# A change to a kernel

A Trainium2 kernel in raw Bass. Each change is traced through the code before it is run; then its result is given, and at the end why.

## The inputs

The reference program's inputs, by name, type and shape:

~~~text
x: float32 [32, 32, 256]
ctx_1024: float32 [32, 257, 256]
mask_1x1xSxS2_fk1: float32 [1, 1, 32, 257]
L0_xattn_Wq: float32 [256, 256]
L0_xattn_bq: float32 [256]
L0_xattn_Wk: float32 [256, 256]
L0_xattn_bk: float32 [256]
L0_xattn_Wv: float32 [256, 256]
L0_xattn_bv: float32 [256]
L0_xattn_Wo: float32 [256, 256]
L0_xattn_bo: float32 [256]
L0_attn_Wqkv: float32 [256, 768]
L0_attn_conv_w: float32 [256, 16, 4]
L0_attn_conv_b: float32 [256]
L0_attn_null_k: float32 [1, 1, 256]
L0_attn_null_v: float32 [1, 1, 256]
L0_attn_W_out: float32 [256, 256]
L0_attn_b_out: float32 [256]
L0_ffn_router_w: float32 [8, 256]
L0_ffn_w1: float32 [8, 1024, 256]
L0_ffn_b1: float32 [8, 1024]
L0_ffn_w2: float32 [8, 256, 1024]
L0_ffn_b2: float32 [8, 256]
L1_xattn_Wq: float32 [256, 256]
L1_xattn_Wk: float32 [256, 256]
L1_xattn_Wv: float32 [256, 256]
L1_xattn_Wo: float32 [256, 256]
L1_xattn_q_norm_w: float32 [16]
L1_xattn_k_norm_w: float32 [16]
L1_ffn_w_gate: float32 [256, 8]
L1_ffn_w1: float32 [8, 256, 512]
L1_ffn_w3: float32 [8, 256, 512]
L1_ffn_w2: float32 [8, 512, 256]
~~~

## The kernel

This version passes the check below. Parts that the changes do not touch are left out, as marked.

~~~python
from contextlib import ExitStack
import concourse.bass as bass
import numpy as np
from concourse import mybir
F32 = mybir.dt.float32
U32 = mybir.dt.uint32
I32 = mybir.dt.int32
ALU = mybir.AluOpType
ACT = mybir.ActivationFunctionType
AX_X = mybir.AxisListType.X
P = 128
B, T, D = 32, 32, 256
S = 257
NH, HD = 16, 16
KC = D // P
NT = B * T // P
QB = P // T
# ... lines 18 to 21 left out
TOK = B * T
E_ = 8
H0, H1 = 1024, 512
TOPK = 2
EB = 4
NTILE = (TOPK * TOK + E_ * (P - 1)) // P
ROUNDS = -(-NTILE // EB)
LAST = NTILE - (ROUNDS - 1) * EB
assert LAST > 1
CF = 4
NKEY = T // CF + 1
# ... lines 33 to 37 left out
C_CS, C_BD, C_KEEP, C_EVEN, C_RQ, C_RK = 178, 1202, 1458, 1586, 1588, 1620
C_IOTA = C_RK + 32 * (KW2 + 1)
C_TRI, C_ONES = C_IOTA + E_, C_IOTA + E_ + P
C_THR = C_ONES + P
C_TILE = C_THR + NT
# ... lines 43 to 49 stand in the diff
NVEC = 14
def shape_constants():
    c = np.zeros((P, NCONST), np.float32)
    p = np.arange(P)
    c[:, C_IDENT:C_IDENT + P] = np.eye(P)
# ... lines 55 to 60 stand in the diff
    d = np.arange(D)
    turn = (np.outer(d, d) % D) * (2 * np.pi / D)
    cs = np.concatenate([np.cos(turn), np.sin(turn)], 1).reshape(KC, P, 2 * D)
    c[:, C_CS:C_CS + KC * 2 * D] = cs.transpose(1, 0, 2).reshape(P, -1)
    turn = (np.outer(p % T, p % T) % T) * (2 * np.pi / T)
    mine = (p[:, None] // T == p[None] // T)
    c[:, C_BD:C_BD + P] = np.cos(turn) * mine
    c[:, C_BD + P:C_BD + 2 * P] = -np.sin(turn) * mine
    q = (p % T)[:, None]
    c[:, C_KEEP:C_KEEP + P] = (p[:, None] // T == p[None] // T) & (p[:, None] <= p[None])
    def rope(pos, theta):
        freqs = np.float32(theta) ** (-np.arange(0, HD, 2, dtype=np.float32) / np.float32(HD))
        ang = pos.astype(np.float32)[:, None] * freqs[None]
        return np.concatenate([np.cos(ang), np.cos(ang), -np.sin(ang), np.sin(ang)], 1) * HD ** 0.5
    c[:, C_RQ:C_RQ + 32] = rope(p % T, 32.0)
# ... lines 76 to 101 left out
def perceiver_block(nc, io, out):
    ctx = ExitStack()
    with ctx:
        def sb(name, shape, dt=F32):
            return ctx.enter_context(nc.sbuf_tensor(name, shape, dt))
# ... lines 107 to 111 left out
        const = sb("const", [P, NCONST])
        vec = sb("vec", [P, NVEC])
        ident = const[:, C_IDENT:C_IDENT + P]
        x = sb("x", [P, NT, D])
        xn = sb("xn", [P, NT, D])
# ... lines 117 to 141 left out
            def take(self, *shape):
                n = int(np.prod(shape))
                v = arena[:, self.at:self.at + n]
                self.at += n
                assert self.at <= 26000, self.at
                if len(shape) == 1:
                    return v
                names = "abcd"[:len(shape)]
                return v.rearrange(f"p ({' '.join(names)}) -> p {' '.join(names)}",
                                   **{m: s for m, s in zip(names, shape)})
# ... lines 152 to 166 left out
        zeroed = sem("zeroed")
        blank = sem("blank")
        gathered = [sem(f"gathered{h}") for h in range(2)]
# ... lines 170 to 179 left out
        xs = [Signals(sem, f"cross{l}_") for l in range(2)]
        selfs = [Signals(sem, f"self{l}_") for l in range(2)]
        ms = Signals(sem, "experts_")
        OF = [len(range(k, NTILE, EB)) for k in range(EB)]
        ar = Arena()
        ctxb = [ar.take(KC, QS) for _ in range(2)]
        dctx = [ar.take(KC, QB, LASTKEY) for _ in range(2)]
        ktb = [ar.take(KC, S) for _ in range(2)]
        vb = [ar.take(KW2, D) for _ in range(2)]
        kraw = [[ar.take(KW2, D) for _ in range(QB)] for _ in range(2)]
        ksq = [ar.take(KW2, D) for _ in range(2)]
        kn = [ar.take(KW2, D) for _ in range(2)]
        krope = [ar.take(KW2, D) for _ in range(2)]
        ka = ar.take(KW2, D)
        kb = ar.take(KW2, D)
        lraw, lsq = ar.take(D), ar.take(D)
        kss = ar.take(QB * KW2, NH)
        kr = ar.take(QB * KW2, NH)
        lss, lr = ar.take(NH), ar.take(NH)
        assert ar.at < 21024
        probT = [ar.take(KW2, 4, P) for _ in range(2)]
        parts_of = ar.take(P)
# ... lines 202 to 209 stand in the diff
        rowsum = [xsmall[:, 8 + 4 * i:12 + 4 * i] for i in range(2)]
        rcp = [xsmall[:, 16 + 4 * i:20 + 4 * i] for i in range(2)]
        rowmax = [xsmall[:, 24 + 4 * i:28 + 4 * i] for i in range(2)]
        root_v = sb("root_v", [P, NT * NH])
        root_t = sb("root_t", [P, NT * NH])
        root_y = sb("root_y", [P, NT * NH], I32)
        qss = root_t
        qr = sb("qr", [P, NT * NH])
        rope_q = ropew[:, 0:32]
        KEYS_AHEAD = (2, 8)
# ... lines 220 to 226 stand in the diff
            pair = (n + c - k2) // 2 if isinstance(n, int) else it + (k + c - k2) // 2
            return n + c, k2, (j + by) % QB, pair
        def there(n):
            return not isinstance(n, int) or 0 <= n < NT
        def batch(n, j):
# ... lines 232 to 237 left out
        ar = Arena()
        kT = ar.take(KC, TOK)
        vT = ar.take(KC, TOK)
# ... lines 241 to 249 left out
        av = [ar.take(NH, HD) for _ in range(2)]
        avT = [ar.take(KC, P) for _ in range(2)]
        aft = [ar.take(2 * D) for _ in range(2)]
        KG = HG * KQ
        ar = Arena()
        xpad = ar.take(NT, NH, PAD)
        xpadT = ar.take(GH, TOK)
        gram = [[ar.take(GH, P) for _ in range(2)] for _ in range(4)]
        gout = [ar.take(GH, P) for _ in range(2)]
        mixed = [ar.take(NH, HD) for _ in range(2)]
        keep = const[:, C_KEEP:C_KEEP + P]
        ar = Arena()
        HC = (H0 // P, H1 // P)
        EW = (KC * H0 + H0 // P * D, 2 * KC * H1 + H1 // P * D)
        ew = [ar.take(max(EW)) for _ in range(EB)]
# ... lines 265 to 275 stand in the diff
        used = [sb(f"used{i}", [P, 2 * E_]) for i in range(4)]
        more_than = sb("more_than", [P, E_, NT])
        slot_base = sb("place", [P, NT, E_])
        picked = sb("picked", [P, NT, E_])
        slotf = sb("slotf", [P, TOPK, NT])
        slot = sb("slot", [P, TOPK, NT], U32)
# ... lines 282 to 289 stand in the diff
        lg = sb("lg", [P, NT, E_])
        pr = sb("pr", [P, NT, E_])
        top = sb("top", [P, NT, 8])
        topi = sb("topi", [P, NT, 8], U32)
        topf = sb("topf", [P, NT, 8])
        gsm = sb("gsm", [P, 4, NT])
# ... lines 296 to 301 left out
        def _(sp):
            sp.dma_start(x[:, :, :], io["x"].rearrange("(t p) d -> p t d", p=P)).then_inc(x_loaded, 16)
            sp.dma_start(const[:, :], io["const"]).then_inc(const_loaded, 16)
            sp.dma_start(vec[:, :], io["vec"]).then_inc(const_loaded, 16)
            def cross_weights(l):
                for dst, src in ((wq[l], "q"), (wkv[l], "kv"), (wo[l], "o")):
                    sp.dma_start(dst[:, :, :], io[f"w{l}{src}"].rearrange("(c p) n -> p c n", p=P)).then_inc(wx_loaded[l], 16)
            cross_weights(0)
            def load_ctx(l, k, n):
                sp.dma_start(ctxb[k], io["ctxT"].rearrange("(c p) n -> p c n", p=P)[:, :, bass.ds(n * QS, QS)])\
                  .then_inc(xs[l][f"ctx{k}"], 16)
            def cross_loads(l):
                load_ctx(l, 0, 0)
                load_ctx(l, 1, 1)
                if l == 0:
                    for c in range(KC):
                        sp.dma_start(ctxl[:, c, :], io["ctxT"].rearrange("(c p) (b s) -> c p b s", p=P, s=S)[c, :, :, LASTKEY],
                                     allow_slow_non_contiguous=True)\
                          .then_inc(lastkeys_loaded, 16)
                    for h in range(QB):
                        sp.dma_start(negmask[T * h:T * h + T, :], io["mask"]).then_inc(mask_loaded, 16)
                    sp.dma_start(bo_bc[:, :], io["bo"]).then_inc(mask_loaded, 16)
                    sp.dma_start(wqkv[:, :, :], io["wqkv"].rearrange("(c p) n -> p c n", p=P)).then_inc(wa_loaded, 16)
                    sp.dma_start(wout[:, :, :], io["wout"].rearrange("(c p) n -> p c n", p=P)).then_inc(wa_loaded, 16)
# ... lines 326 to 331 stand in the diff
                        sp.wait_ge(xs[l]["dc"], (2 * it + k - 1) * QB)
                        load_ctx(l, k, 2 * it + k)
            def expert_traffic(l):
                q = ms
                base = l * NTILE
                def weights(m, k):
                    e = sp.value_load(tile_expert[0:1, bass.ds(m, 1)], min_val=0, max_val=E_ - 1)
                    sp.dma_start(ew[k][:, 0:EW[l]], io[f"ew{l}"][:, bass.ds(e * EW[l], EW[l])]).then_inc(q[f"w{k}"], 16)
                    if l == 0:
# ... lines 341 to 349 stand in the diff
                sp.wait_ge(scattered, 16 * TOPK * NT * (l + 1))
                for k in range(EB):
# ... lines 352 to 369 stand in the diff
            sp.dma_start(rw1[:, :, :], io["rw1"].rearrange("(c p) n -> p c n", p=P)).then_inc(weights_in, 16)
# ... lines 371 to 381 stand in the diff
        def after(eng, sem, value):
            if not isinstance(value, int) or value > 0:
                eng.wait_ge(sem, value)
        def slots(eng, slot, first, last=None):
            for s in range(first, 0 if last is None else last):
                slot(s // QB, s // QB % 2, s % QB, None)
            if last is not None:
                return
            for k in range(2):
                for j in range(QB):
                    slot(k, k, j, None)
            with eng.Fori(1, NT // 2 - 1) as it:
                for k in range(2):
                    for j in range(QB):
                        slot(2 * it + k, k, j, it)
            for k in range(2):
                for j in range(QB):
                    slot(NT - 2 + k, k, j, None)
# ... lines 400 to 407 left out
        def tiles(eng, body):
            for k in range(EB):
                body(k, k, 0, 2)
            with eng.Fori(1, ROUNDS - 1) as it:
                for k in range(EB):
                    body(EB * it + k, k, it, 2)
            for k in range(LAST):
                body(NTILE - LAST + k, k, ROUNDS - 1, min(2, LAST - 1 - k))
        @block.tensor
        def _(pe):
            mm = nc.tensor.matmul
            def turn_xn(s):
                if s == 0:
                    pe.wait_ge(const_loaded, 32)
                for b in range(4):
                    pe.wait_ge(ln_norm, 8 * s + 2 * b + 2)
# ... lines 424 to 430 stand in the diff
                def last_values():
                    pe.wait_ge(lastkeys_loaded, 16 * KC)
                    for m in range(KC):
# ... lines 434 to 441 left out
                def turn_last_keys():
                    pe.wait_ge(q["lastkeys"], 5)
                    for c in range(KC):
                        ins = nc.tensor.transpose(bank[5][:, c * B:c * B + B], lraw[0:B, c * P:c * P + P], ident[0:B, 0:B])
                    ins.then_inc(q["lastkeys"], 1)
                def emptied_before(n, k, j, w, kind):
                    b = batch(n, j)
                    n2, _, j2, _ = ahead(n, k, j, 0, TURN_AHEAD)
                    n3, _, j3, _ = ahead(n, k, j, 0, KEYS_AHEAD[l])
                    if kind == "values" and there(n3):
                        pe.wait_ge(q["kc"], KW2 * batch(n3, j3) + w + 1)
                    elif kind != "turned" and l == 1 and there(n2):
                        pe.wait_ge(q["tc"], KW2 * batch(n2, j2) + w + 1)
# ... lines 455 to 458 left out
                def keys(n, k, j, it, w):
# ... lines 460 to 472 left out
                def turn_keys(n, k, j, it, w):
# ... lines 474 to 477 left out
                    pe.wait_ge(q["krope"], batch(n2, j2) + 1)
# ... lines 479 to 481 left out
                def values(n, k, j, it, w):
# ... lines 483 to 492 left out
                    pe.wait_ge(q["dc"], batch(n2, j2) + 1)
# ... lines 494 to 528 left out
                def weigh(n, k, j, it):
# ... lines 530 to 544 left out
                    for i in range(4):
                        ins = mm(bank[5][32 * i:32 * i + 32, P:2 * P], rcp[j % 2][:, i:i + 1].to_broadcast([P, 32]), ident,
                                 start=True, stop=True)
                    ins.then_inc(q["pvw"], 1)
                def project(n, k, j):
                    if j != OUT_SLOT or (isinstance(n, int) and n == 0):
                        return
                    output(n - 1, k ^ 1)
# ... lines 553 to 559 stand in the diff
                def second_slot(n, k, j, it):
                    scores(n, k, j, it)
                    turn_keys(n, k, j, it, 0)
                    turn_keys(n, k, j, it, 1)
                    turns(n, k, j, it, 0)
                    keys(n, k, j, it, 0)
                    turns(n, k, j, it, 1)
                    if there(n):
                        project(n, k, j)
                    keys(n, k, j, it, 1)
# ... lines 570 to 572 left out
                def slot(n, k, j, it):
# ... lines 574 to 648 left out
            def self_short():
# ... lines 650 to 684 left out
                def weigh(n):
                    pe.wait_ge(q["ptc"], n + 1)
                    pe.wait_ge(q["vbd"], min(n + 2, NT))
                    for a in range(2 * HG):
                        at, end = HG * HD * a, min(HG * HD * (a + 1), D)
# ... lines 690 to 746 left out
            def self_gram():
# ... lines 748 to 778 left out
                def turn_back(n):
                    pe.wait_ge(q["outc"], n + 1)
# ... lines 781 to 794 left out
            def experts(l, s):
                q = ms
                base = l * NTILE
# ... lines 798 to 821 left out
                def turn(m, k, it):
# ... lines 823 to 826 left out
                    ins.then_inc(q["xst"], 1)
                def hidden(m, k, it):
                    pe.wait_ge(q["xsc"], base + m + 1)
                    pe.wait_ge(q[f"w{k}"], (32 if l == 0 else 16) * (2 * l * OF[k] + it + 1))
                    for half in range(2):
# ... lines 832 to 835 left out
                        for i in range(4):
                            for c in range(KC):
                                at = c * H0 + (4 * half + i) * P if l == 0 else half * KC * H1 + c * H1 + i * P
# ... lines 839 to 841 left out
                def lower(m, k):
                    pe.wait_ge(q["upc"], 2 * base + (2 if l == 0 else 1) * (m + 1))
                    after(pe, q["dnc"], base + m - 1)
                    for i in range(nh):
                        at = EW[l] - nh * D + i * D
                        ins = mm(bank[4 + k % 2][:, 0:D], eh[k % 2][:, i, :], ew[k][:, at:at + D], start=(i == 0), stop=(i == nh - 1))
                    ins.then_inc(q["dnw"], 1)
# ... lines 849 to 874 left out
        def _(act):
# ... lines 876 to 885 left out
            def cross(l, early=False):
# ... lines 887 to 896 left out
                def keys(n, k, j, it, w):
# ... lines 898 to 976 left out
                def slot(n, k, j, it):
# ... lines 978 to 996 left out
                elif early:
                    last_values()
                    act.wait_ge(q["lastkeys"], 2)
                    A(lsq[0:B, :], lraw[0:B, :], ACT.Square).then_inc(q["lastkeys"], 1)
                    slots(act, slot, -KEYS_AHEAD[l], 1 - EARLY)
                else:
                    qsq = outT.rearrange("p c n -> p (c n)").rearrange("p (t d) -> p t d", t=NT)
                    for t in range(NT):
                        act.wait_ge(q["qw"], t + 1)
                        A(qsq[:, t, :], bank[4 + t % 2][:, 0:D], ACT.Square)
                        A(xn[:, t, :], bank[4 + t % 2][:, 0:D], copy).then_inc(q["qc"], 1)
# ... lines 1008 to 1022 left out
            def self_short():
# ... lines 1024 to 1028 left out
                def compressed(kind, c):
                    act.wait_ge(q["cvw"], KC * kind + c + 1)
# ... lines 1031 to 1074 left out
            def self_gram():
# ... lines 1076 to 1089 left out
                def weighed(n):
                    act.wait_ge(q["pvw"], n + 1)
                    after(act, q["backw"], n - 1)
                    A(gout[n % 2].rearrange("p r q -> p (r q)"), bank[2][:, :], copy).then_inc(q["outc"], 1)
# ... lines 1094 to 1102 left out
            def experts(l):
                q = ms
                base = l * NTILE
# ... lines 1106 to 1108 left out
                else:
                    act.wait_ge(routed, ROUTED[l]["less_max"])
                    A(gsm[:, 1, :], gsm[:, 0, :], ACT.Exp).then_inc(gate_exp, 1)
                def body(m, k, it, more=True):
# ... lines 1113 to 1121 left out
                    else:
                        after(act, q["upc"], 2 * base + m - 1)
                        act.wait_ge(q["upw"], 2 * base + 2 * m + 1)
# ... lines 1125 to 1137 left out
        def _(dve):
            V = nc.vector
            own = Tally(ln_own)
            def mine(ins):
                dve.wait_ge(ln_own, own.inc(ins))
            def stats(t):
                return V.bn_stats(ln_stats[:, t, :], x[:, t, :])
            def ln(s):
# ... lines 1146 to 1155 left out
                V.tensor_scalar(ln_ve[:, :], ln_mv[:, :, 1], 1e-5, None, ALU.add).then_inc(ln_var, 1)
                dve.wait_ge(ln_std, s + 1)
                mine(V.reciprocal(ln_rs[:, :], ln_sd[:, :]))
                for t in range(NT):
# ... lines 1160 to 1165 stand in the diff
            def cross(l, early=False):
                q = xs[l]
                def maxima(n, k, j, it, half):
                    n2, k2, j2, pair = ahead(n, k, j, it, 1)
                    if not there(n2):
                        return
                    b2 = batch(n2, j2)
# ... lines 1173 to 1177 left out
                    two = slice(2 * half, 2 * half + 2)
                    if l == 0:
# ... lines 1180 to 1185 left out
                        V.tensor_scalar(negmax[p][:, two], rowmax[p][:, two], -1.0, None, ALU.mult).then_inc(q["negmax"], 1)
# ... lines 1187 to 1189 left out
                def shares(n, k, j, it):
                    if not there(n):
                        return
                    b, p = batch(n, j), j % 2
# ... lines 1194 to 1196 left out
                def turned(n, k, j, it):
                    if not there(n):
                        return
                    b = batch(n, j)
                    dve.wait_ge(q["turnw"], KW2 * b + 2)
                    after(dve, q["pvw"], b - 1)
                    V.tensor_copy(probT[j % 2][:, 1, :, :].rearrange("p i q -> p (i q)"), bank[4][:, :]).then_inc(q["turnc"], 1)
                def merge(n, k, j):
# ... lines 1205 to 1224 stand in the diff
                    xv = x.rearrange("p t d -> p (t d)")[:, bass.ds(n * D, D)]
                    ins = V.tensor_tensor(xv, xv, bank[5][:, 0:D], ALU.add)
                    if isinstance(n, int) and n == NT - 1:
                        ins.then_inc(x_ready, 1)
# ... lines 1229 to 1231 left out
                    V.bn_stats(ln_stats.rearrange("p t s -> p (t s)")[:, bass.ds(n * 6, 6)],
                               x.rearrange("p t d -> p (t d)")[:, bass.ds(n * D, D)])
                def sums(n, k, j, it):
                    n2, k2, j2, pair = ahead(n, k, j, it, SUMS_AHEAD)
                    if not there(n2):
                        return
                    b2 = batch(n2, j2)
# ... lines 1239 to 1241 left out
                    V.tensor_reduce(kss[:, KW2 * j2:KW2 * j2 + KW2, :].rearrange("p w h -> p (w h)"),
                                    ksq[j2 % 2].rearrange("p w (h d) -> p (w h) d", d=HD), AX_X, ALU.add).then_inc(q["ss"], 1)
# ... lines 1244 to 1253 left out
                def norm(n, k, j, it):
                    n2, k2, j2, pair = ahead(n, k, j, it, NORM_AHEAD)
                    if not there(n2):
                        return
                    b2 = batch(n2, j2)
                    after(dve, q["krope"], b2 - 1)
                    dve.wait_ge(q["kc"], KW2 * b2 + KW2)
                    V.tensor_tensor(kn[j2 % 2].rearrange("p w (h d) -> p (w h) d", d=HD),
                                    kraw[k2][j2].rearrange("p w (h d) -> p (w h) d", d=HD),
                                    kr[:, KW2 * j2:KW2 * j2 + KW2, :].rearrange("p w h -> p (w h)").unsqueeze(2)
                                    .to_broadcast([P, KW2 * NH, HD]), ALU.mult).then_inc(q["kn"], 1)
# ... lines 1265 to 1275 left out
                def queries(half, step):
# ... lines 1277 to 1283 left out
                    if step == 1:
                        dve.wait_ge(q["qc"], 4 * half + 4)
                        mine(V.tensor_reduce(qss[:, 0:nh], h3(q1), AX_X, ALU.add))
                        inv_root(qr[:, 0:nh], qss[:, 0:nh], nh, mine)
                    elif step == 2:
                        mine(V.tensor_tensor(h3(q0), h3(q0), qr[:, 0:nh].unsqueeze(2).to_broadcast([P, nh, HD]), ALU.mult))
                        dve.wait_ge(q["rw"], 1)
                        mine(V.tensor_tensor(h3(q1), h3(q0), bc(rope_q[:, 0:HD], HD), ALU.mult))
                    else:
                        if half:
                            dve.wait_ge(q["qrope"], 1)
                        V.tensor_tensor(h3(q2)[:, :, 0:8], h3(q0)[:, :, 8:16], bc(rope_q[:, HD:HD + 8], 8), ALU.mult)
                        mine(V.tensor_tensor(h3(q2)[:, :, 8:16], h3(q0)[:, :, 0:8], bc(rope_q[:, HD + 8:2 * HD], 8), ALU.mult))
                        V.tensor_tensor(q0, q1, q2, ALU.add).then_inc(q["qrope"], 1)
                def second_slot(n, k, j, it):
# ... lines 1299 to 1306 stand in the diff
                    shares(n, k, j, it)
                    maxima(n, k, j, it, 1)
                    if j == OUT_SLOT and there(n) and not (isinstance(n, int) and n == 0):
                        added(n - 1)
                    turned(n, k, j, it)
                    sums(n, k, j, it)
                    if isinstance(n, int) and n == 0 and j > 0:
                        queries(1, j)
                def slot(n, k, j, it):
                    if l == 1:
# ... lines 1317 to 1324 stand in the diff
                    maxima(n, k, j, it, 1)
                    shares(n, k, j, it)
                    if j == OUT_SLOT and there(n) and not (isinstance(n, int) and n == 0):
                        added(n - 1)
                    turned(n, k, j, it)
                if l == 0:
                    dve.wait_ge(mask_loaded, 16 * (QB + 1))
                    mine(V.tensor_scalar(negmask[:, :], negmask[:, :], -1e9, None, ALU.mult))
                    for t in range(NT):
# ... lines 1334 to 1340 stand in the diff
                    mine(V.tensor_reduce(lss[0:B, :], lsq[0:B, :].rearrange("p (h d) -> p h d", d=HD), AX_X, ALU.add))
# ... lines 1342 to 1356 stand in the diff
                heads = lambda n: sc[n % 2][:, 0:NH, :]
                def values(n):
                    dve.wait_ge(q["vrw"], n + 1)
                    after(dve, q["pvw"], n - 1)
                    V.tensor_tensor(vbd[n % 2][0:KG, :], bank[0][0:KG, 0:D], const[0:KG, C_HEAD:C_HEAD + D], ALU.mult)\
                     .then_inc(q["vbd"], 1)
                def scores(n):
                    dve.wait_ge(q["sw"], n + 1)
                    after(dve, q["ptw"], n - 1)
                    V.tensor_tensor(heads(n).rearrange("p (c h) k -> p c h k", c=KC),
                                    upper[:, 0:KC, 0:8 * KQ].rearrange("p c (h k) -> p c h k", k=KQ),
                                    const[:, C_OWN:C_OWN + KQ].unsqueeze(1).unsqueeze(1).to_broadcast([P, KC, 8, KQ]), ALU.add)\
# ... lines 1369 to 1373 left out
                def sums(n):
# ... lines 1375 to 1377 left out
                def norm(n):
                    dve.wait_ge(q["pvw"], n + 1)
                    after(dve, q["avw"], n - 1)
                    V.tensor_tensor(av[n % 2], bank[0][:, D:2 * D].rearrange("p (h d) -> p h d", d=HD),
                                    srcp[:, :].unsqueeze(2).to_broadcast([P, NH, HD]), ALU.mult).then_inc(q["normed"], 1)
# ... lines 1383 to 1390 left out
                V.scalar_tensor_tensor(x[:, :, :], bank[7][:, 0:D].unsqueeze(1).to_broadcast([P, NT, D]),
                                       const[:, C_FIRST:C_FIRST + 1], x[:, :, :], ALU.mult, ALU.add).then_inc(q["bias"], 1)
                dve.wait_ge(q["bias"], 1)
                for i in range(4):
                    kind, c = divmod(i, 2)
                    first = (kcT[:, c, :, 0:1] if kind == 0 else
                             vcT[:, c, :, :, :].rearrange("p n r (b k) -> p (n r b) k", k=NKEY)[:, :, 0:1])
                    V.tensor_copy(first, vec[:, (V_NK, V_NV)[kind] + c:(V_NK, V_NV)[kind] + c + 1].unsqueeze(1)
                                  .to_broadcast([P, first.shape[1], 1])).then_inc(q["null"], 1)
# ... lines 1400 to 1412 left out
            def self_gram():
# ... lines 1414 to 1420 left out
                def norm(n):
                    dve.wait_ge(q["backw"], n + 1)
                    o = bank[3][:, :].rearrange("p (h e) -> p h e", e=PAD)
                    mine(V.reciprocal(srcp[:, :], o[:, :, HD]))
                    V.tensor_tensor(mixed[n % 2], o[:, :, 0:HD], srcp[:, :].unsqueeze(2).to_broadcast([P, NH, HD]), ALU.mult)\
                     .then_inc(q["normed"], 1)
                    dve.wait_ge(q["normed"], n + 1)
                    finish(V.tensor_tensor(x[:, n, :], x[:, n, :], mixed[n % 2].rearrange("p h d -> p (h d)"), ALU.add),
                           q["xadd"], n)
                    if n < NT - 1:
                        dve.wait_ge(q["xadd"], n + 1)
                        stats(n)
                turned(1)
                for n in range(NT):
                    for g in (0, 2):
                        dve.wait_ge(q["exp"], 4 * n + g + 1)
                        v = gram[g][n % 2]
                        V.tensor_tensor(v, v, keep.unsqueeze(1).to_broadcast([P, GH, P]), ALU.mult).then_inc(q["keptv"], 1)
# ... lines 1439 to 1443 left out
            def experts(l, s):
                q = ms
                base = l * NTILE
# ... lines 1447 to 1454 left out
                b3 = lambda v: v.unsqueeze(2).to_broadcast([P, NT, E_])
                if l == 0:
                    mine(V.tensor_reduce(gsm[:, 0, :], pr[:, :, :], AX_X, ALU.max))
                    V.tensor_tensor(lg[:, :, :], pr[:, :, :], b3(gsm[:, 0, :]), ALU.subtract).then_inc(routed, 1)
                    dve.wait_ge(gate_exp, l + 1)
                    mine(V.tensor_reduce(gsm[:, 0, :], lg[:, :, :], AX_X, ALU.add))
                    mine(V.reciprocal(gsm[:, 1, :], gsm[:, 0, :]))
                    mine(V.tensor_tensor(pr[:, :, :], lg[:, :, :], b3(gsm[:, 1, :]), ALU.mult))
                for t in range(NT):
                    ins = V.max(top[:, t, :], pr[:, t, :])
                mine(ins)
                for t in range(NT):
# ... lines 1467 to 1472 stand in the diff
                    mine(V.reciprocal(gsm[:, 1, :], gsm[:, 0, :]))
                    V.tensor_tensor(gsm[:, 2, :], top[:, :, 0], gsm[:, 1, :], ALU.mult)
                    mine(V.tensor_tensor(gsm[:, 3, :], top[:, :, 1], gsm[:, 1, :], ALU.mult))
                else:
                    V.tensor_tensor(gsm[:, 0, :], top[:, :, 1], top[:, :, 0], ALU.subtract).then_inc(routed, 1)
                    dve.wait_ge(gate_exp, l + 1)
                    mine(V.tensor_scalar(gsm[:, 0, :], gsm[:, 1, :], 1.0, None, ALU.add))
                    mine(V.reciprocal(gsm[:, 2, :], gsm[:, 0, :]))
                    mine(V.tensor_tensor(gsm[:, 3, :], gsm[:, 1, :], gsm[:, 2, :], ALU.mult))
                iota = const[:, C_IOTA:C_IOTA + E_].unsqueeze(1).to_broadcast([P, NT, E_])
                for i in range(TOPK):
                    ins = V.tensor_tensor(onehot[i][:, :, :], iota, b3(topf[:, :, i]), ALU.is_equal)
                mine(ins)
                flat = lambda v: v.rearrange("p t e -> p (t e)")
                V.tensor_tensor(chosen[:, :], flat(onehot[0]), flat(onehot[1]), ALU.add).then_inc(routed, 1)
                if l == 0:
                    V.tensor_tensor(gate[:, :, :], onehot[0][:, :, :], b3(gsm[:, 2, :]), ALU.mult)
                    mine(V.tensor_tensor(lg[:, :, :], onehot[1][:, :, :], b3(gsm[:, 3, :]), ALU.mult))
                    V.tensor_tensor(gate[:, :, :], gate[:, :, :], lg[:, :, :], ALU.add).then_inc(routed, 1)
# ... lines 1492 to 1509 left out
                V.tensor_copy(slot[:, :, :], slotf[:, :, :]).then_inc(routed, 1)
# ... lines 1511 to 1513 left out
                V.tensor_scalar(tile_expert[:, :], tilef[:, :], float(E_ - 1), None, ALU.min).then_inc(routed, 1)
                if l == 0:
# ... lines 1516 to 1518 left out
                    for t in range(NT):
                        dve.wait_ge(q["cwb"], t + 1)
                        V.tensor_tensor(x[:, t, :], x[:, t, :], bank[4 + t % 2][:, 0:D], ALU.add).then_inc(q["cwbc"], 1)
                def turned(m, k):
                    dve.wait_ge(q["xst"], base + m + 1)
                    V.tensor_copy(exT[k % 2].rearrange("p c q -> p (c q)"), bank[0][:, 0:D]).then_inc(q["xsc"], 1)
                def prod(m, k):
                    if l == 1:
                        dve.wait_ge(q["silu"], m + 1)
                        dve.wait_ge(q["upw"], 2 * base + 2 * m + 2)
                        V.tensor_tensor(eh[k % 2][:, 0:nh, :].rearrange("p c q -> p (c q)"), bank[2][:, :], esilu[k % 2],
                                        ALU.mult).then_inc(q["upc"], 1)
                def outputs(m, k, it):
# ... lines 1532 to 1555 stand in the diff
                    if t < NT - 1 and l == 0:
# ... lines 1557 to 1562 stand in the diff
                (lambda: cross(0), self_short, lambda: experts(0, 2),
                 lambda: cross(1), self_gram, lambda: experts(1, 5))[s]()
        @block.gpsimd
        def _(pool):
            G = nc.gpsimd
            own = Tally(pool_own)
            def cross(l):
                q = xs[l]
                def rope(dst, src, r, first, m, sem_name, base):
                    h4 = lambda v: v.rearrange("p w (h d) -> p w h d", d=HD)
                    table = ropew[0:r, 32 + 32 * first:32 + 32 * (first + m)].rearrange("p (w k) -> p w k", k=2 * HD)
                    bc = lambda a, b: table[:, :, a:b].unsqueeze(2).to_broadcast([r, m, NH, b - a])
                    of, turned, straight = h4(src), h4(kb[0:r, 0:m, :]), h4(ka[0:r, 0:m, :])
                    G.tensor_tensor(turned[:, :, :, 0:8], of[:, :, :, 8:16], bc(HD, HD + 8), ALU.mult).then_inc(q["turned"], 1)
                    G.tensor_tensor(turned[:, :, :, 8:16], of[:, :, :, 0:8], bc(HD + 8, 2 * HD), ALU.mult).then_inc(q["turned"], 1)
                    G.tensor_tensor(straight, of, bc(0, HD), ALU.mult).then_inc(q["turned"], 1)
                    pool.wait_ge(q["turned"], 3 * base + 3)
                    G.tensor_tensor(dst, ka[0:r, 0:m, :], kb[0:r, 0:m, :], ALU.add).then_inc(q[sem_name], 1)
# ... lines 1581 to 1589 left out
                def last_column(n, k, j, it):
# ... lines 1591 to 1595 left out
                    G.tensor_copy(ktb[j2 % 2][:, :, LASTKEY:S], klast[:, :, bass.ds(b2, 1)]).then_inc(q["kl"], 1)
                def differ(n, k, j, it):
# ... lines 1598 to 1604 left out
                    G.tensor_tensor(dctx[k2][:, :, j2, :], of[:, :, 0:LASTKEY],
                                    of[:, :, LASTKEY:S].to_broadcast([P, KC, LASTKEY]), ALU.subtract).then_inc(q["dc"], 1)
                def spread(n, k, c):
                    after(pool, q["scores"], QB * (n - 1))
                    G.tensor_tensor(xq[k][:, c, :, :, :],
# ... lines 1610 to 1612 left out
                                    ALU.mult).then_inc(q["qbd"], 1)
                def slot(n, k, j, it):
# ... lines 1615 to 1626 left out
                else:
# ... lines 1628 to 1637 left out
                    G.memset(mark[:, :], 0.0).then_inc(q["rw"], 1)
# ... lines 1639 to 1652 left out
            def self_short():
# ... lines 1654 to 1658 left out
                G.memset(mark[:, :], 0.0).then_inc(blanked, 1)
                pool.wait_ge(wa_loaded, 48)
                G.tensor_tensor(bdw.rearrange("p a (h o) -> p a h o", o=HD),
                                cw[:, :, :].unsqueeze(2).to_broadcast([P, KC * CF, 8, HD]),
                                const[:, C_HM1:C_HM1 + 8].unsqueeze(1).unsqueeze(3).to_broadcast([P, KC * CF, 8, HD]),
                                ALU.mult).then_inc(q["bdw"], 1)
# ... lines 1665 to 1673 left out
            def self_gram():
# ... lines 1675 to 1677 left out
                own.inc(G.memset(xpad[:, :, :, HD + 1:PAD], 0.0))
                pool.wait_ge(pool_own, own.n)
                G.memset(mark[:, :], 0.0).then_inc(q["pads"], 1)
                for n in range(NT):
                    for g in (1, 3):
                        pool.wait_ge(q["exp"], 4 * n + g + 1)
                        v = gram[g][n % 2]
                        G.tensor_tensor(v, v, keep.unsqueeze(1).to_broadcast([P, GH, P]), ALU.mult).then_inc(q["keptg"], 1)
            def experts(l, s):
                q = ms
                base = l * NTILE
                pool.wait_ge(zeroed, 32)
                pool.wait_ge(routed, ROUTED[l]["slots"])
                pool.wait_ge(ln_norm, NT * (s + 1))
# ... lines 1692 to 1705 stand in the diff
            cross(1)
            self_gram()
            experts(1, 5)
def kernel(**inputs):
    import concourse.bacc as _bacc
    from concourse.bass_utils import run_bass_kernel_spmd as _run
    a = {k: np.asarray(v) for k, v in inputs.items()}
    cols = lambda v: v.reshape(-1, KC, P).transpose(2, 0, 1).reshape(P, -1)
    rows = lambda v: np.broadcast_to(v.reshape(1, -1), (P, v.size))
    chunks = lambda w: w.reshape(E_, -1, P, w.shape[2]).transpose(2, 0, 1, 3).reshape(P, E_, -1)
    expert_rows = lambda *w: np.concatenate([chunks(m) for m in w], 2).reshape(P, -1)
    kv = lambda k, v: np.concatenate([k, v], 1)
    arrays = {
        "x": a["x"].reshape(TOK, D),
# ... lines 1720 to 1745 left out
~~~

## The check

Each version is built for the chip and then run in the instruction-level simulator with its race detector on. The run must end, and the outputs must be finite and agree with the reference within bounds. A version can fail by a data race, a semaphore race, a deadlock, NaN or inf, wrong values, a read of memory that it has not written, or a refusal by the build. The simulator fills memory that was never written with NaN and refuses most reads of bytes that still belong to an earlier tile.

## Change 1, to the kernel above

~~~diff
--- before.py
+++ after.py
@@ -43,7 +43,9 @@
 C_HEAD = C_TILE + NTILE
 C_OWN = C_HEAD + D
 C_FIRST = C_OWN + QB * NKEY
-NCONST = C_FIRST + 1
+C_TOKEN = C_FIRST + 1
+NCONST = C_TOKEN + NT
+ROW = D + 2
 HG = 3
 KQ = QB * NKEY
 V_BQ, V_BK, V_BV, V_CB, V_BO, V_NK, V_NV = 0, 2, 4, 6, 8, 10, 12
@@ -55,6 +57,7 @@
     c[:, C_SAME:C_SAME + 32] = (p[:, None] // T % 2 == np.arange(32)[None] // HD)
     c[:, C_PAIR:C_PAIR + 2] = (p[:, None] // HD % 2 == np.arange(2)[None]) * HD ** -0.5
     c[:, C_EVEN:C_EVEN + 2] = (p[:, None] // HD % 2 == np.arange(2)[None])
+    c[:, C_TOKEN:C_TOKEN + NT] = p[:, None] + P * np.arange(NT)[None] + 1
     same = (p[:, None] // HD == np.arange(8)[None])
     c[:, C_HM1:C_HM1 + 8] = same
     c[:, C_HM16:C_HM16 + 8] = same * D ** -0.5
@@ -202,8 +205,8 @@
         assert ar.at < 21536
         ar.at = 21536
         xq = [ar.take(KC, QB, 2, T) for _ in range(2)]
-        both = ar.take(KC, 2, P)
-        joined, second = ar.take(KC, P), ar.take(KC, P)
+        both = [ar.take(KC, 2, P) for _ in range(2)]
+        joined, second = [v.rearrange("p (c q) -> p c q", c=KC) for v in (lraw, lsq)]
         prob = [ar.take(4, S) for _ in range(2)]
         xsmall = ar.take(64)
         negmax = [xsmall[:, 4 * i:4 * i + 4] for i in range(2)]
@@ -220,7 +223,7 @@
         DIFF_AHEAD = (2, 7)
         SUMS_AHEAD, NORM_AHEAD, ROPE_AHEAD, TURN_AHEAD = 7, 3, 3, 2
         EARLY = 3
-        OUT_SLOT = 2
+        OUT_SLOT = 3
         def ahead(n, k, j, it, by):
             c = (j + by) // QB
             k2 = (k + c) % 2
@@ -265,11 +268,14 @@
         eb1 = [ar.take(H0 // P) for _ in range(EB)]
         eh = [ar.take(H0 // P, P) for _ in range(2)]
         esilu = [ar.take(H1) for _ in range(2)]
-        exs = [ar.take(D) for _ in range(EB)]
+        exs = [ar.take(ROW) for _ in range(EB)]
         exT = [ar.take(KC, P) for _ in range(2)]
         eys = [ar.take(D) for _ in range(2)]
-        eyg = [[ar.take(D) for _ in range(TOPK)] for _ in range(NT)]
-        zero = sb("zero", [P, D])
+        eyg = ar.take(NT, TOPK, D)
+        xrow = eyg.rearrange("p t i d -> p (t i d)")[:, 0:NT * ROW].rearrange("p (t w) -> p t w", w=ROW)
+        zero = sb("zero", [P, ROW])
+        unlike = sb("unlike", [P, 1])
+        dest = [sb(f"dest{k}", [P, 1], U32) for k in range(EB)]
         onehot = [sb(f"onehot{i}", [P, NT, E_]) for i in range(TOPK)]
         chosen = sb("chosen", [P, NT * E_])
         seen = [sb(f"seen{i}", [P, 2 * NT, E_]) for i in range(4)]
@@ -282,8 +288,8 @@
         ends = sb("ends", [P, NTILE, E_])
         tilef = sb("tilef", [P, NTILE])
         tile_expert = sb("tile_expert", [P, NTILE], I32)
-        xslot = [nc.dram_tensor(f"xslot{l}", [NTILE * P, D], F32, kind="Internal").ap() for l in range(2)]
-        yslot = [nc.dram_tensor(f"yslot{l}", [NTILE * P, D], F32, kind="Internal").ap() for l in range(2)]
+        xslot = [nc.dram_tensor(f"xslot{l}", [NTILE * P, ROW], F32, kind="Internal").ap() for l in range(2)]
+        ytok = [nc.dram_tensor(f"ytok{l}", [TOPK * (TOK + 1), D], F32, kind="Internal").ap() for l in range(2)]
         rw0 = sb("rw0", [P, KC, E_])
         rw1 = sb("rw1", [P, KC, E_])
         b2sb = sb("b2sb", [E_, D])
@@ -326,6 +332,8 @@
                     sp.dma_start(cw[:, :, :], io["conv"]).then_inc(wa_loaded, 16)
                     cross_weights(1)
                     sp.dma_start(normw[:, :, :], io["normw"]).then_inc(normw_loaded, 16)
+                if l == 1:
+                    expert_results(0)
                 with sp.Fori(1, NT // 2) as it:
                     for k in range(2):
                         sp.wait_ge(xs[l]["kw"], (2 * it + k - 1) * QB * KW2)
@@ -341,9 +349,6 @@
                         sp.dma_start(eb1[k], io["b1"][:, bass.ds(e * (H0 // P), H0 // P)]).then_inc(q[f"w{k}"], 16)
                 def tokens(m, k):
                     sp.dma_start(exs[k], xslot[l][bass.ds(m * P, P), :]).then_inc(q[f"xs{k}"], 16)
-                def store(m, k):
-                    sp.wait_ge(q["dnc"], base + m + 1)
-                    sp.dma_start(yslot[l][bass.ds(m * P, P), :], eys[k % 2]).then_inc(q[f"ys{k % 2}"], 16)
                 sp.wait_ge(routed, ROUTED[l]["tiles"])
                 weights(0, 0)
                 weights(1, 1)
@@ -352,18 +357,25 @@
                     tokens(k, k)
                 for k in range(2, EB):
                     weights(k, k)
-                def turn_over(m, k, more):
-                    if more:
-                        sp.wait_ge(q["xst"], base + m + 1)
-                        tokens(m + EB, k)
-                        sp.wait_ge(q["dnw"], base + m + 1)
-                        weights(m + EB, k)
-                    store(m, k)
+                def turn_over(m, k):
+                    sp.wait_ge(q["xst"], base + m + 1)
+                    sp.wait_ge(q["dest"], base + m + 1)
+                    tokens(m + EB, k)
+                    sp.wait_ge(q["dnw"], base + m + 1)
+                    weights(m + EB, k)
                 with sp.Fori(0, ROUNDS - 2) as it:
                     for k in range(EB):
-                        turn_over(EB * it + k, k, True)
-                for m in range((ROUNDS - 2) * EB, NTILE):
-                    turn_over(m, m % EB, m + EB < NTILE)
+                        turn_over(EB * it + k, k)
+                for m in range((ROUNDS - 2) * EB, NTILE - EB):
+                    turn_over(m, m % EB)
+            def expert_results(l):
+                for k in range(2):
+                    sp.wait_ge(ms[f"ys{k}"], 16 * (l + 1) * ((NTILE + 1 - k) // 2))
+                for h in range(2):
+                    for i in range(TOPK):
+                        first = i * (TOK + 1) + 1 + h * TOK // 2
+                        sp.dma_start(eyg[:, h * NT // 2:h * NT // 2 + NT // 2, i, :],
+                                     ytok[l][first:first + TOK // 2, :].rearrange("(t p) d -> p t d", p=P)).then_inc(gathered[h], 16)
             cross_loads(0)
             sp.dma_start(rw0[:, :, :], io["rw0"].rearrange("(c p) n -> p c n", p=P)).then_inc(weights_in, 16)
             sp.dma_start(b2sb[:, :], io["b2"]).then_inc(weights_in, 16)
@@ -371,11 +383,12 @@
             sp.wait_ge(blank, 1)
             for l in range(2):
                 sp.dma_start(xslot[l].rearrange("(t p) d -> p t d", p=P),
-                             zero[:, :].unsqueeze(1).to_broadcast([P, NTILE, D])).then_inc(zeroed, 16)
+                             zero[:, :].unsqueeze(1).to_broadcast([P, NTILE, ROW])).then_inc(zeroed, 16)
             expert_traffic(0)
             sp.wait_ge(ms["dnw"], NTILE)
             cross_loads(1)
             expert_traffic(1)
+            expert_results(1)
             sp.wait_ge(x_ready, 6)
             sp.dma_start(out.rearrange("(t p) d -> p t d", p=P), x[:, :, :]).then_inc(out_stored, 16)
             sp.wait_ge(out_stored, 16)
@@ -424,7 +437,7 @@
                     for t in range(2):
                         for c in range(KC):
                             ins = nc.tensor.transpose(bank[b][:, (2 * t + c) * P:(2 * t + c + 1) * P],
-                                                      xn[:, 2 * b + t, c * P:c * P + P], ident)
+                                                      (xrow if s in (2, 5) else xn)[:, 2 * b + t, c * P:c * P + P], ident)
                     ins.then_inc(ln_turned, 1)
             def cross(l, early=False):
                 q = xs[l]
@@ -553,7 +566,7 @@
                 def output(n, k):
                     pe.wait_ge(q["joined"], n + 1)
                     if not isinstance(n, int) or n + 1 < NT:
-                        pe.wait_ge(q["outc"], QB * n + QB + 2)
+                        pe.wait_ge(q["outc"], QB * n + QB + OUT_SLOT)
                     for c in range(KC):
                         ins = mm(bank[5][:, 0:D], joined[:, c, :], wo[l][:, c, :], start=(c == 0), stop=(c == KC - 1))
                     ins.then_inc(q["ow"], 1)
@@ -1160,6 +1173,8 @@
                     to, of = xn[:, t, :], x[:, t, :]
                     if s == 4:
                         to, of = xpad[:, t, :, 0:HD], of.rearrange("p (h d) -> p h d", d=HD)
+                    elif s in (2, 5):
+                        to = xrow[:, t, 0:D]
                     V.tensor_scalar(to, of, ln_mv[:, t, 0:1], ln_rs[:, t:t + 1], ALU.subtract, ALU.mult).then_inc(ln_norm, 1)
             def finish(ins, q, t):
                 ins.then_inc(x_ready if t == NT - 1 else q, 1)
@@ -1205,20 +1220,20 @@
                     b = batch(n, j)
                     dve.wait_ge(q["partc"], b + 1)
                     if j == 0:
-                        after(dve, q["joined"], n)
-                    V.tensor_tensor(both[:, :, :, T * j:T * j + T],
+                        after(dve, q["joined"], n - 1)
+                    V.tensor_tensor(both[k][:, :, :, T * j:T * j + T],
                                     bank[5][:, 0:P].rearrange("p (c e q) -> p c e q", c=KC, e=2),
                                     parts_of.rearrange("p (c e q) -> p c e q", c=KC, e=2), ALU.mult).then_inc(q["outc"], 1)
-                def join(n):
+                def join(n, k):
                     dve.wait_ge(q["outc"], QB * n + QB)
                     after(dve, q["ow"], n)
                     for c in range(KC):
                         V.scalar_tensor_tensor(second[:, c, :].rearrange("p (j q) -> p j q", j=QB),
-                                               both[:, c, 1, :].rearrange("p (j q) -> p j q", j=QB), const[:, C_EVEN + 1:C_EVEN + 2],
+                                               both[k][:, c, 1, :].rearrange("p (j q) -> p j q", j=QB), const[:, C_EVEN + 1:C_EVEN + 2],
                                                vlast[l][:, c, bass.ds(n * QB, QB)].unsqueeze(2).to_broadcast([P, QB, T]),
                                                ALU.mult, ALU.add).then_inc(q["half"], 1)
                     dve.wait_ge(q["half"], KC * n + KC)
-                    V.scalar_tensor_tensor(joined, both[:, :, 0, :], const[:, C_EVEN:C_EVEN + 1], second, ALU.mult, ALU.add)\
+                    V.scalar_tensor_tensor(joined, both[k][:, :, 0, :], const[:, C_EVEN:C_EVEN + 1], second, ALU.mult, ALU.add)\
                      .then_inc(q["joined"], 1)
                 def added(n):
                     dve.wait_ge(q["ow"], n + 1)
@@ -1299,8 +1314,8 @@
                     n0, k0, j0, _ = ahead(n, k, j, it, -1)
                     if not (isinstance(n, int) and n == -1 and j == QB - 2):
                         norm(n, k, j, it)
-                    if j == 1 and there(n) and not (isinstance(n, int) and n == 0):
-                        join(n - 1)
+                    if j == OUT_SLOT - 1 and there(n) and not (isinstance(n, int) and n == 0):
+                        join(n - 1, k ^ 1)
                     if there(n0):
                         merge(n0, k0, j0)
                     maxima(n, k, j, it, 0)
@@ -1317,8 +1332,8 @@
                         second_slot(n, k, j, it)
                         return
                     n0, k0, j0, _ = ahead(n, k, j, it, -1)
-                    if j == 1 and there(n) and not (isinstance(n, int) and n == 0):
-                        join(n - 1)
+                    if j == OUT_SLOT - 1 and there(n) and not (isinstance(n, int) and n == 0):
+                        join(n - 1, k ^ 1)
                     if there(n0):
                         merge(n0, k0, j0)
                     maxima(n, k, j, it, 0)
@@ -1334,7 +1349,7 @@
                         ins = V.tensor_tensor(x[:, t, :], x[:, t, :], bo_bc[:, :], ALU.add)
                     mine(ins)
                     slots(dve, slot, -KEYS_AHEAD[l])
-                elif early:
+                elif early == "last keys":
                     dve.wait_ge(q["lastkeys"], 1)
                     V.tensor_copy(lraw[0:B, :], bank[7][0:B, 0:D]).then_inc(q["lastkeys"], 1)
                     dve.wait_ge(q["lastkeys"], 3)
@@ -1342,15 +1357,21 @@
                     inv_root(lr[0:B, :], lss[0:B, :], NH, mine, B)
                     V.tensor_tensor(lsq[0:B, :].rearrange("p (h d) -> p h d", d=HD), lraw[0:B, :].rearrange("p (h d) -> p h d", d=HD),
                                     lr[0:B, :].unsqueeze(2).to_broadcast([B, NH, HD]), ALU.mult).then_inc(q["lastkeys"], 1)
-                    slots(dve, slot, -KEYS_AHEAD[l], 1 - EARLY)
-                    norm(-1, 1, QB - 2, None)
+                    return
+                elif early:
+                    if early == "two batches' sums":
+                        slots(dve, slot, -KEYS_AHEAD[l], 2 - SUMS_AHEAD)
+                    else:
+                        slots(dve, slot, 2 - SUMS_AHEAD, 3 - SUMS_AHEAD)
                     return
                 else:
+                    slots(dve, slot, 3 - SUMS_AHEAD, 1 - EARLY)
+                    norm(-1, 1, QB - 2, None)
                     for step in range(1, 4):
                         queries(0, step)
                     slots(dve, slot, 1 - EARLY)
                 merge(NT - 1, 1, QB - 1)
-                join(NT - 1)
+                join(NT - 1, 1)
                 added(NT - 1)
             def self_short():
                 q = selfs[0]
@@ -1467,6 +1488,8 @@
                     ins = V.max_index(topi[:, t, :], top[:, t, :], pr[:, t, :])
                 mine(ins)
                 mine(V.tensor_copy(topf[:, :, 0:2], topi[:, :, 0:2]))
+                V.tensor_copy(xrow[:, :, D:D + 1], const[:, C_TOKEN:C_TOKEN + NT].unsqueeze(2))
+                mine(V.tensor_copy(xrow[:, :, D + 1:D + 2], topf[:, :, 0:1]))
                 if l == 0:
                     mine(V.tensor_tensor(gsm[:, 0, :], top[:, :, 0], top[:, :, 1], ALU.add))
                     mine(V.tensor_scalar(gsm[:, 0, :], gsm[:, 0, :], 1e-8, None, ALU.add))
@@ -1532,24 +1555,36 @@
                     after(dve, q[f"ys{k % 2}"], 16 * (l * (OF[k % 2] + OF[k % 2 + 2]) + EB // 2 * it + k // 2))
                     dve.wait_ge(q["dnw"], base + m + 1)
                     V.tensor_copy(eys[k % 2], bank[4 + k % 2][:, 0:D]).then_inc(q["dnc"], 1)
+                def places(m, k):
+                    after(dve, q["dest"], base + m)
+                    V.tensor_tensor(unlike[:, :], exs[k][:, D + 1:D + 2], tilef[:, bass.ds(m, 1)], ALU.not_equal).then_inc(q["unlike"], 1)
+                    dve.wait_ge(q["unlike"], base + m + 1)
+                    V.scalar_tensor_tensor(dest[k][:, :], unlike[:, :], float(TOK + 1), exs[k][:, D:D + 1], ALU.mult, ALU.add)\
+                     .then_inc(q["dest"], 1)
                 def body(m, k, it, more=2):
                     if more > 0:
                         prod(m + 1, (k + 1) % EB)
                     if more > 1:
                         turned(m + 2, (k + 2) % EB)
                     outputs(m, k, it)
+                    if more > 1:
+                        places(m + 2, (k + 2) % EB)
                 turned(0, 0)
+                places(0, 0)
                 prod(0, 0)
                 turned(1, 1)
+                places(1, 1)
                 tiles(dve, body)
                 if l == 0:
-                    cross(1, early=True)
+                    cross(1, early="last keys")
                 for t in range(NT):
-                    dve.wait_ge(gathered[t // (NT // 2)], 16 * TOPK * (NT // 2) * (l + 1))
+                    if l == 0 and t == NT // 2:
+                        cross(1, early="two batches' sums")
+                    dve.wait_ge(gathered[t // (NT // 2)], 16 * TOPK * (l + 1))
                     for i in range(TOPK):
                         if t == 0 and i == 0 and l == 0:
                             dve.wait_ge(q["cwbc"], NT)
-                        ins = V.scalar_tensor_tensor(x[:, t, :], eyg[t][i], gsm[:, 2 + i, t:t + 1], x[:, t, :],
+                        ins = V.scalar_tensor_tensor(x[:, t, :], eyg[:, t, i, :], gsm[:, 2 + i, t:t + 1], x[:, t, :],
                                                      ALU.mult, ALU.add)
                         if t < NT - 1 or i == 0:
                             mine(ins)
@@ -1557,6 +1592,8 @@
                         stats(t)
                 if t == NT - 1:
                     ins.then_inc(x_ready, 1)
+                if l == 0:
+                    cross(1, early="a third batch's sums")
             V.memset(zero[:, :], 0.0).then_inc(blank, 1)
             for s in range(6):
                 ln(s)
@@ -1692,14 +1729,16 @@
                 at = lambda i, t: bass.IndirectOffsetOnAxis(ap=slot[:, i, t:t + 1], axis=0)
                 for t in range(NT):
                     for i in range(TOPK):
-                        G.indirect_dma_start(out=xslot[l], out_offset=at(i, t), in_=xn[:, t, :], in_offset=None)\
+                        G.indirect_dma_start(out=xslot[l], out_offset=at(i, t), in_=xrow[:, t, :], in_offset=None)\
                             .then_inc(scattered, 16)
-                for k in range(2):
-                    pool.wait_ge(q[f"ys{k}"], 16 * (l + 1) * ((NTILE + 1 - k) // 2))
-                for t in range(NT):
-                    for i in range(TOPK):
-                        G.indirect_dma_start(out=eyg[t][i], out_offset=None, in_=yslot[l], in_offset=at(i, t))\
-                            .then_inc(gathered[t // (NT // 2)], 16)
+                for m in range(NTILE):
+                    k = m % EB
+                    pool.wait_ge(q["dest"], base + m + 1)
+                    if m:
+                        pool.wait_ge(q[f"ys{(m - 1) % 2}"], 16 * (l * ((NTILE + m % 2) // 2) + (m - 1) // 2 + 1))
+                    pool.wait_ge(q["dnc"], base + m + 1)
+                    G.indirect_dma_start(out=ytok[l], out_offset=bass.IndirectOffsetOnAxis(ap=dest[k][:, 0:1], axis=0),
+                                         in_=eys[k % 2], in_offset=None).then_inc(q[f"ys{k % 2}"], 16)
             cross(0)
             self_short()
             experts(0, 2)
~~~

### Trace

1. The hunks in order.
- Constants: `C_TOKEN` holds token number plus 1, `ROW = 258`.
- Cross arena: `both` doubled, `joined` and `second` become views of `lraw` and `lsq`.
- `OUT_SLOT` goes from 2 to 3.
- Expert arena: `exs` widened to `ROW`, `eyg` one view, `xrow` aliases its start. New `unlike` and `dest[k]`.
- DRAM: `xslot` widened, `yslot` replaced by `ytok` of 2050 rows.
- SP: `store` removed, `turn_over` waits on `dest`, `expert_results` loads `eyg` on `gathered[h]`.
- PE: `turn_xn` reads `xrow` at s = 2, 5. `output` waits on `outc` later.
- DVE: `ln` writes `xrow`, `merge` and `join` use `both[k]`, the early part of `cross(1)` is split in three, two tag columns are written, `places` is new.
- Pool: scatter from `xrow`, then an indirect scatter of `eys` into `ytok` on `ys0`, `ys1`.

2. Sizes. NT = 8, QB = 4, NTILE = (2048 + 1016) // 128 = 23, ROUNDS = 6, LAST = 3, OF = [6, 6, 6, 5]. The cross arena gains 512 for `both` and loses 512 for `joined` and `second`. The expert arena gains 4 × 2 words. `xrow` takes 8 × 258 = 2064 of the 4096 words of `eyg`. Space closes.

3. Does `output` wait for a count that can arrive? Slot (n+1, 3) on PE projects tile n and needs `outc` ≥ 4n + 7. On DVE, slot (n+1, 3) merges batch (n+1, 2) = 4n + 6, which raises `outc` to 4n + 7, and `added(n)` waits on `ow` later in that slot. The count arrives, and that merge's read of `bank[5]` ends before the matmul writes it.

4. `both[k]`. Tile n is written from slot (n, 1), where `merge` with j = 0 waits `joined` ≥ n − 1, that is `join(n-2)`, the last reader of the same half. `join(n-1, k ^ 1)` runs in slot (n, 2) on the other half after `outc` ≥ 4n. The final `join(7, 1)` reads `both[1]`, which tile 7 wrote. Both directions are ordered.

5. `joined` and `second` over `lraw` and `lsq`. In layer 1, `join(0)` first writes them in slot (1, 2), after four merges that depend on scores and so on `last_column`, which reads `klast`, the end of the `lastkeys` chain. Some of the waits of that chain are left out. Whether a new `Arena()` overlaps `lraw` with expert buffers also lies in omitted lines.

6. `xrow` writers. `ln(2)` writes columns 0:256 and counts `ln_norm`. Columns 256 and 257 are written in `experts` before the `slot` increment of `routed`, and `mine` on the second copy waits for its completion. Pool waits `ROUTED[l]["slots"]` and `ln_norm` before the scatter. No `routed` increment is added. Does `expert_results` overwrite `xrow` too early? It waits for all `ys`, which follow `dnc`, the token loads and `scattered`, so every reader of `xrow` is finished. At s = 5, `ln` follows the DVE reads of `eyg` from layer 0, which carry `mine`.

7. `places` coverage and counts. m = 0 and 1 come first. The bodies for m = 0 to 19 place 2 to 21. The tail has `more` = 2, 1, 0, so m = 20 places 22. That is 23 increments of `dest` per layer, matching `base`. `exs[k]` is read after `turned(m)`, which waits `xst` ≥ base + m + 1, and that follows the load. The reload waits `dest` ≥ base + m + 1. `unlike` is rewritten only after `dest` ≥ base + m.

8. Is `dest[k]` overwritten while the scatter of tile m still reads it? `places(m+4)` runs in body(m+2) after `outputs(m+2)`. For m + 2 = 2 the wait is `ys0` ≥ 16 × (0 + 1), the scatter of tile 0. For m + 2 = 6 (it = 1, k = 2) it is 16 × 3 = 48, tiles 0, 2, 4. The wait closes the hazard. At the start of layer 1, DVE has passed `gathered`, which follows all scatters.

9. Pool wait values. m = 1, l = 0: `ys0` ≥ 16, tile 0. m = 2: `ys1` ≥ 16, tile 1. m = 22: `ys1` ≥ 16 × 11, all odd tiles. With l = 1, m = 1 adds (24 // 2) = 12 even tiles and m = 2 adds (23 // 2) = 11 odd tiles. These agree with `expert_results`, which waits 12 and 11 per layer. Each scatter waits for the one before, so each semaphore has one DMA in flight.

10. Is there a cycle? Scatter m needs `dest` m+1 and `dnc` m+1. `outputs(m+2)` needs scatter m, which needs only body(m). SP's `turn_over(m)` needs `places(m)`, issued in body(m−2). No loop forms.

11. Addresses. A token's row is n + 1 when `topf[..., 0]` equals `tilef[m]`, else n + 1 + 1025. The load starts at i × 1025 + 1 + 512h, and its last row is 2049, inside 2050. Every token has both its slots, so all loaded rows are written. Pad rows are zero, so they go to row 0 (expert 0 tiles) or row 1025, and neither is loaded. `tilef` is unclamped, but tiles past the end hold pad rows only. How `tilef` is formed is left out.

12. Repeated indices. Pad rows of one tile share an index in one scatter. The Trainium skill, "DMA: Bandwidth & Descriptors", says indices must be unique and that a repeated row keeps one writer's data. Here that row is never read, so values are unaffected. Repeats across DMAs are ordered by step 9. Whether the simulator refuses repeats within one DMA, the Trainium skill does not say.

13. `gathered`. Each half gets 2 DMAs per layer, and DVE waits 32(l + 1), the full count. `expert_results(0)` sits in `cross_loads(1)` after `load_ctx(1, 0, 0)` and `load_ctx(1, 1, 1)` and before the loop. It needs only `dnc` and the Pool scatters, which DVE and Pool finish before their `cross(1)`.

14. The split early part. Slots −8 to −6 run before the wait on `gathered[1]`, slot −5 after the loop, slots −4 and −3 in the main call. `sums` looks 7 ahead, so slots −7, −6, −5 serve batches 0, 1, 2. Each range is covered once. Deferring slots −4, −3 and the `norm` past `ln(3)` hangs only if PE or ACT needs them before `turn_xn(3)` or `ln_std`. PE's early slots end at −3 by the same bound, where `turn_keys` two ahead is still at tile −1. ACT's early slot body is left out.

15. `x_ready` after t = 7 is raised before the third early call, which does not touch `x` in the printed lines. Are there other readers of `xn` at s = 2 and 5? The printed ones, the transpose and the scatter, are both moved.

16. Weighing. No printed line shows a certain fault. The possible ones, in order of meeting, are the repeated pad index of step 12, the unseen ACT dependence of step 14, and the aliases of step 5. The riskiest new access is the rewrite of `dest[k]` under a live scatter, closed by the `ys{k % 2}` wait in `outputs`. The version is expected to pass.

Verdict before the run: it passes the check (chance of passing: 62 in 100).

### Result

The version passed the check. It also gave the right result on a Trainium2 chip.

## Why change 1 passed

A near version failed with a data race:

~~~text
RaceCondition: Single-core race (core 0)
WRITE(ytok0) without proper synchronization with prior op WRITE(ytok0) that updates experts_ys1 to 160, but this WRITE only waited on experts_ys1 >= 144. Both are SDMA packets (numbered per (queue, engine) ring, over the whole run, in the order their producers registered them): prior is packets on SWDGE queue 0 (qPoolDynamic) engines 0,1,2,3,4,5,6,7,8,9,10,11,12,13,14,15 (#35 on engine 0); current is packets on SWDGE queue 0 (qPoolDynamic) engines 0,1,2,3,4,5,6,7,8,9,10,11,12,13,14,15 (#36 on engine 0): the two DMAs spray these bytes over their engines differently (or the simulator does not kn [cut]
[cut]
~~~

From that version to this one:

~~~diff
--- before.py
+++ after.py
@@ -1735,4 +1735,6 @@
                     k = m % EB
                     pool.wait_ge(q["dest"], base + m + 1)
+                    if m:
+                        pool.wait_ge(q[f"ys{(m - 1) % 2}"], 16 * (l * ((NTILE + m % 2) // 2) + (m - 1) // 2 + 1))
                     pool.wait_ge(q["dnc"], base + m + 1)
                     G.indirect_dma_start(out=ytok[l], out_offset=bass.IndirectOffsetOnAxis(ap=dest[k][:, 0:1], axis=0),
~~~

The weak place is the new scatter into `ytok[l]`. Pad rows of `xslot` are zero, so `places` sends them to row 0 or row `TOK + 1` = 1025. Two tiles that both hold pad rows can therefore write the same DRAM row. The rule comes from the Trainium skill, "DMA: Bandwidth & Descriptors": DMAs on one queue are not ordered, and only the completion semaphore orders them. The message agrees.

The prior write raises `experts_ys1` to 160, the tenth odd scatter, tile 19. The current write had seen only 144. That fits tile 20: its `dnc` wait inherits DVE's wait in `outputs` for tile 19 (it = 4, k = 3), 16 × (2 × 4 + 1) = 144. Tile 21 would have inherited 160. The shared row is likely 1025; the message as printed does not name it.

The added line `pool.wait_ge(q[f"ys{(m - 1) % 2}"], ...)` gives, for m = 20 and l = 0, `ys1` ≥ 16 × (19 // 2 + 1) = 160, exactly the missing value. Each scatter now starts after the previous one has landed.

`expert_results` loads rows 1 to 1024 and 1026 to 2049, never the pad rows, so the near version would likely give right values on a chip (not run).

The trace in hindsight. Steps 9, 11 and 12 decided it: pad rows share an index, and the Pool wait orders consecutive scatters. Their counts hold (12 even tiles, 11 odd, last row 2049). Step 16 named the `dest[k]` rewrite as riskiest; the near run points to the repeated `ytok` row instead.

Step 10 is false in "needs only body(m)": scatter m also waits for scatter m − 1 on `ys`. No cycle follows. Step 6 is false in one detail: the last layer 0 read of `eyg` (t = 7, i = 1) carries `x_ready`, not `mine`; the run shows no race from it.

Steps 5 and 11 (`tilef`) rested on left-out lines, and step 14 guessed PE's early bound. The run shows that none of these broke the kernel, and that the simulator accepted repeated pad indices within one scatter. The chip run gave the right result with them.

To carry over. When an indirect scatter sends padding rows to a shared dump row, check whether successive DMAs hit that row and compute the wait on the previous DMA's completion count for the last tiles. A wait inherited from a double buffer covers the tile two back, not the neighbour.
